# A change to a kernel

A Trainium2 kernel in raw Bass. Each change is traced through the code before it is run; then its result is given, and at the end why.

## The inputs

From the reference program:

~~~python
kernel_name = 'mk_cond_seq_d4_seqx_r4_57fb8c'
~~~

The reference program's inputs, by name, type and shape:

~~~text
x: float32 [2, 1024, 256]
cond_1024: float32 [2, 256]
L0_cond_Wm: float32 [256, 1536]
L0_cond_bm: float32 [1536]
L0_cond_Lam_re: float32 [64]
L0_cond_Lam_im: float32 [64]
L0_cond_B_re: float32 [64, 256]
L0_cond_B_im: float32 [64, 256]
L0_cond_C_re: float32 [256, 64]
L0_cond_C_im: float32 [256, 64]
L0_cond_D_diag: float32 [256]
L0_cond_log_step: float32 [64]
L0_cond_Wc: float32 [256, 512]
L0_cond_bc: float32 [512]
L0_cond_W1: float32 [256, 1024]
L0_cond_b1: float32 [1024]
L0_cond_W2: float32 [1024, 256]
L0_cond_b2: float32 [256]
L1_cond_norm1_w: float32 [256]
L1_cond_film1_w: float32 [256, 512]
L1_cond_film1_b: float32 [512]
L1_cond_q_w: float32 [256, 256]
L1_cond_q_b: float32 [256]
L1_cond_k_w: float32 [256, 256]
L1_cond_k_b: float32 [256]
L1_cond_v_w: float32 [256, 256]
L1_cond_v_b: float32 [256]
L1_cond_proj_w: float32 [256, 256]
L1_cond_proj_b: float32 [256]
L1_cond_norm2_w: float32 [256]
L1_cond_film2_w: float32 [256, 512]
L1_cond_film2_b: float32 [512]
L1_cond_mlp_w1: float32 [256, 1024]
L1_cond_mlp_b1: float32 [1024]
L1_cond_mlp_w2: float32 [1024, 256]
L1_cond_mlp_b2: float32 [256]
L2_cond_ln_g: float32 [256]
L2_cond_ln_b: float32 [256]
L2_cond_W1: float32 [256, 256]
L2_cond_b1: float32 [256]
L2_cond_W2: float32 [256, 8192]
L2_cond_b2: float32 [8192]
L3_cond_ln_g: float32 [256]
L3_cond_ln_b: float32 [256]
L3_cond_Wg: float32 [256, 256]
L3_cond_bg: float32 [256]
L3_cond_Wb: float32 [256, 256]
L3_cond_bb: float32 [256]
L3_cond_Wqkv: float32 [768, 256]
L3_cond_bqkv: float32 [768]
L3_cond_Wp: float32 [256, 256]
L3_cond_bp: float32 [256]
L3_cond_W1: float32 [1024, 256]
L3_cond_b1: float32 [1024]
L3_cond_W2: float32 [256, 1024]
L3_cond_b2: float32 [256]
~~~

## The kernel

This version passes the check below. Parts that the changes do not touch are left out, as marked.

~~~python
from contextlib import ExitStack
import numpy as np
import concourse.bass as bass
from concourse import mybir
F32 = mybir.dt.float32
BF16 = mybir.dt.bfloat16
F32R = mybir.dt.float32r
I32 = mybir.dt.int32
ALU = mybir.AluOpType
ACT = mybir.ActivationFunctionType
AX_X = mybir.AxisListType.X
P = 128
B, T, D = 2, 1024, 256
KB = D // P
NT = T // P
HALF = 512
NC = T // HALF
TPC = HALF // P
# ... lines 19 to 22 left out
HEADS, HD = 16, 16
GH = 4
NG = HEADS // GH
RANK = 8
# ... lines 27 to 29 left out
GCOL = 32
# ... lines 31 to 33 left out
NROW = 2
JJ = GH // NROW
HROW = P // NROW
KSTK = len(TERMS) * HD
NPART = 2
KFULL = KSTK + NPART
UNIT = GH * TPC
NUNIT = B * NG * NC
NMAX = NUNIT * UNIT
NSTEP = NUNIT * NT
LEAD = UNIT + 10
NRING = 3
NSLOT = 3
NPLACE = 5
NEB = 3
QJOBS = 2 * KB * NC
NPARTS = 4
NTURN = 3
CW = dict(shift_a=0, scale_a=2, gate_a=4, shift_ff=6, scale_ff=8, gate_ff=10, scale_c=12, shift_c=14,
          f1_scale=16, f1_shift=18, f2_scale=20, f2_shift=22, gamma=24, beta=26)
NCB = 28
# ... lines 55 to 82 left out
SCHED = [("nr", 0), ("nn", 0), ("gk", 0), ("ba", 0), ("n0", 0), ("sx", 1), ("bu", 0), ("gg", 0), ("sq", 1), ("cg", 0), ("as", 0), ("bu", 1), ("gr", 0), ("gg", 1),
# ... lines 84 to 90 left out
SCHED += FIRST[1:] + [("h0", 1)]
SCHED += [("qk", 0), ("lb", 0), ("att", 0), ("az", 0), ("n1", 1), ("ao", 0), ("qk", 1), ("pr", 0), ("pn", 0),
          ("att", 1), ("ws", 2), ("az", 1)]
SECOND = mlps(1, "n2", {0: [None, ("pr", 1), ("pn", 1)]},
              {NTILE: [("x2", 0)], NTILE + 1: [("a1", 0)], NTILE + 2: [("g", 0)], NTILE + 3: [("a2", 0)], NTILE + 4: [("f2", 0)],
               NTILE + 5: [("fn", 0)], NTILE + 7: [("n3", 0), ("qk3", 0), ("qk3", 1)],
               NTILE + 8: [("qk3", 2), ("qk3", 3)]})
SCHED += SECOND[:1] + [("ws", 3), ("ao", 1)] + SECOND[1:]
SCHED = [x for x in SCHED if x]
SCHED += [("x2", 1), ("qk3", 4), ("a1", 1), ("g", 1), ("qk3", 5), ("mx", 0), ("qk3", 6), ("mx", 1), ("a2", 1), ("mx", 2), ("mx", 3),
          ("f2", 1), ("qk3", 7), ("mx", 4), ("v3", 0), ("mx", 5), ("v3", 1), ("fn", 1), ("mx", 6), ("v3", 2), ("mx", 7), ("v3", 3),
# ... lines 102 to 114 stand in the diff
        EARLY += 1
assert ("tm", 0) in SCHED
SCHED += weave([("v3", TWO + j) for j in range(TWO)], [("mx", EARLY + j) for j in range(TWO)])
SCHED += [("mx", n) for n in range(EARLY + TWO, LEAD)]
AFTER = {SOLO + 2 * j + i: [(("p3a", "p3")[i], j)] for j in range(TWO - 1) for i in range(2)}
AFTER[SOLO + TWO - 1] += [("st", 0), ("end", 0), ("ea", 0)]
AFTER[SOLO + TWO] += [("eb", 0)]
AFTER[SOLO + TWO + 1] += [("hd", NUNIT - 2)]
AFTER[SOLO + TWO + 2] = [("hx", NUNIT - 2), ("p3a", TWO - 1)]
AFTER[SOLO + TWO + 3] = [("p3", TWO - 1), ("st", 1), ("ea", 1), ("eb", 1)]
AFTER[SOLO + TWO + 4] = [("p3a", TWO), ("p3", TWO)]
# ... lines 126 to 144 left out
def act_jobs(stage, b):
    if stage in ("n0", "m", "n1", "n2", "x2", "n3"):
        return turned(b, stage)
    if stage in ("ma", "mb"):
# ... lines 149 to 155 stand in the diff
        return [(b, "h" + stage[1], i // NF, i % NF)]
    if stage in ("wt", "wv"):
        return [(b, stage, i) for i in range(2)]
    if stage == "qk":
        return [(b, w, c, k) for w in "qk" for c in range(NC) for k in range(KB)]
    if stage in ("att", "az", "ao"):
# ... lines 162 to 175 left out
    if stage in ("a1", "a2"):
# ... lines 177 to 181 left out
    return act_jobs(stage, b) if stage in ("m", "ma", "mb", "n2", "u0", "u1") else []
def dve_jobs(stage, b):
# ... lines 184 to 186 left out
    if stage == "p3a":
        return [(b // TWO, "p3", b % TWO)]
    if stage in ("hd", "hx"):
        return [(b, stage)]
    if stage in ("d0", "d1"):
        b, i = divmod(b, NTILE)
        c, f = divmod(i, NF)
        return [(b, "w2" + stage[1], t) for t in range(c * TPC, (c + 1) * TPC)] if f == NF - 1 else []
    return [(b, "y0", j) for j in y0_tiles(stage)] if stage in ("ya", "y0") else []
def max_jobs(stage, n):
# ... lines 197 to 205 stand in the diff
def order(*stages):
    return {x: n for n, x in enumerate(x for x in SCHED if x[0] in stages)}
def evacuations(jobs):
    seen, out = [0, 0], []
    for _, tag, *_ in jobs:
        by_dve = int(tag in ("ad", "gc", "wt", "wv", "q", "k", "v1", "p", "o", "qk3", "v3", "f2"))
        seen[by_dve] += 1
        out.append((by_dve, seen[by_dve]))
    return out
def build(nc, I, out):
    AJ, DJ, SJ, MJ = number(act_jobs), number(dve_jobs), number(split_jobs), number(max_jobs)
# ... lines 217 to 225 left out
    with ctx:
        def sb(name, shape, dt=F32):
            return ctx.enter_context(nc.sbuf_tensor(name, shape, dt))
        def sem(name):
            return ctx.enter_context(nc.semaphore(name))
        with ExitStack() as halves:
            def half(name, n):
                return halves.enter_context(nc.sbuf_tensor(name, [P, n], F32R))
# ... lines 234 to 237 left out
        with ExitStack() as rounded:
            def at(name, start, shape):
                n = int(np.prod(shape[1:]))
                with ExitStack() as room:
                    if start:
                        room.enter_context(nc.sbuf_tensor(f"BEFORE_{name}", [P, start], F32))
                    return room.enter_context(nc.sbuf_tensor(name, shape, F32R))
            R0, XN0, WA0, C20 = 8192, 33024, 37120, 41216
            STKR = at("STKR", R0, [P, NPLACE * 4096])
            PARTS = [at(f"PARTS{u}", o, [P, 2, 2, HALF]) for u, o in enumerate((XN0, WA0))]
# ... lines 248 to 254 stand in the diff
            QKR = at("QKR", R0 + 8192, [P, 2, KB * T])
            KLR = at("KLR", R0 + 12288, [P, KB * T])
            PTR = at("PTR", R0 + 14336, [P, 2, NTURN, T])
        XT = sb("XT", [P, B, KB, T])
        W12 = sb("W12", [P, 2, KB * FF])
        R = sb("R", [P, 20736])
        X = sb("X", [P, B, NT, D])
        XN = sb("XN", [P, B, NT, D])
# ... lines 263 to 278 left out
        ident = sb("ident", [P, P])
        ST = sb("ST", [P, B, NT, 6])
        MV = sb("MV", [P, B, NT, 2])
# ... lines 282 to 287 stand in the diff
        RSM = sb("RSM", [P, B, NT])
        RVEC = sb("RVEC", [P, 1])
        SG = sb("SG", [P, 2])
# ... lines 291 to 301 left out
        NMC = sb("NMC", [P, UNIT])
# ... lines 303 to 349 left out
        STK = STKR[:, :].rearrange("p (s w j t) -> p s w j t", s=NPLACE, w=2, j=JJ)
        QS, KS = STK[:, :, 0], STK[:, :, 1]
        PB = R[:, 12288:16384].rearrange("p (s j q) -> p s j q", s=2, j=GH)
# ... lines 353 to 355 left out
        RS, RSR = C2[:, HALF:HALF + UNIT], C2[:, HALF + UNIT:HALF + 2 * UNIT]
# ... lines 357 to 360 left out
        PA = ctx.enter_context(nc.psum_tensor("PA", [P, 4, HALF], F32))
        PD = ctx.enter_context(nc.psum_tensor("PD", [P, 4, HALF], F32))
# ... lines 363 to 365 left out
        RECD = nc.dram_tensor("row_reciprocals", [GH, HALF], F32, kind="Internal").ap()
# ... lines 367 to 415 left out
        s_afull = sem("act_bank_full")
        s_aev = sem("act_bank_evacuated")
# ... lines 418 to 446 left out
        s_spill = [[sem(f"parts{b}_stored{u}") for u in range(NPARTS)] for b in range(B)]
        s_stack = [sem(f"group_stack_in{g}") for g in range(B * NG)]
# ... lines 449 to 454 stand in the diff
        s_pv = sem("pv_done")
        s_uo = sem("heads_out_copied")
        s_sumout = sem("row_sums_stored")
        s_sumin = sem("row_sums_spread")
        s_recip = sem("reciprocals_ready")
        s_recout = sem("reciprocals_stored")
# ... lines 461 to 468 left out
        def evacuated(e, *job):
            by_dve, n = AE[AJ[job]]
            e.wait_ge((s_aev, s_aevd)[by_dve], n)
        def slot(gg):
            return (NPLACE - 1, 0, 1)[gg % NSLOT]
        def nmrow_in(e, m):
            e.wait_ge(s_nmrow[m % 4], 16 * NPART * JJ * (m // 4 + 1))
        def qk3_job(j):
            return act_jobs("qk3", j)[0]
        def store_parts(e, j):
            b, _, side, c, k = qk3_job(j)
# ... lines 480 to 487 left out
        def heads_out_stored(e, m):
            gg, c = divmod(m, NC)
            b, g = divmod(gg, NG)
            e.wait_ge(s_hin[b][c], 16 * GH * (g + 1))
# ... lines 492 to 497 left out
        def _(sp):
# ... lines 499 to 531 left out
            for n in range(NLCH + 2):
                if n < NLCH:
                    if n >= 2:
                        sp.wait_ge(s_afull, AJ[(n - 2, "lr")] + 1)
# ... lines 536 to 565 left out
            sp.wait_ge(s_afull, AJ[(1, "h0", NC - 1, NF - 1)] + 1)
# ... lines 567 to 573 left out
            def stack(upto):
                nonlocal loaded
                while loaded < upto:
                    gg = loaded
                    b, g = divmod(gg, NG)
                    k, r = g // (NG // KB), (g * GH * HD) % P
                    if gg >= NSLOT:
                        sp.wait_ge(s_pv, (gg - NSLOT + 1) * NC * NT)
                    for j in range(k * 2 * NC, (k + 1) * 2 * NC):
                        parts_stored(sp, b * QJOBS + j)
                    for h in range(NROW):
                        for side in range(2):
                            rows = slice(h * HROW, h * HROW + KSTK)
                            sp.dma_start(STK[rows, slot(gg), side].bitcast(F32),
                                         DR[b, k, side, r:r + GH * HD].rearrange(
                                             "(j h d) n t -> h (d n) j t", j=JJ, h=NROW)[h]).then_inc(s_stack[gg], 16)
                    loaded += 1
            def ones_rows(gg):
                for h in range(NROW):
                    rows = slice(h * HROW + KSTK, h * HROW + KFULL)
                    sp.dma_start(KS[rows, slot(gg)].rearrange("s j t -> s (j t)").bitcast(F32), ONES[:, :].bitcast(F32)
                                 ).then_inc(s_onein[gg // 2], 16)
# ... lines 596 to 605 left out
            store(range(QJOBS // KB, QJOBS))
            ones_rows(1)
            stack(NSLOT)
# ... lines 609 to 620 stand in the diff
            done = done[:-1] + [(B - 1, NT - TPC, TPC // 2), (B - 1, NT - TPC // 2, TPC // 2)]
            for i, (b, t, n) in enumerate(done):
                sp.wait_ge(s_fin, i + 1)
                sp.dma_start(out[b, t * P:(t + n) * P, :].rearrange("(t p) d -> p t d", p=P), XN[:, b, t:t + n, :]
                             ).then_inc(s_out, 16)
            sp.wait_ge(s_out, 16 * len(done))
        @block.gpsimd
        def _(po):
# ... lines 629 to 634 stand in the diff
                             pattern=[[-1, P]], channel_multiplier=1).then_inc(s_const, 1)
            po.wait_ge(s_tin, 16)
            for b in range(B):
# ... lines 638 to 641 left out
            def link(i):
                cnt[0] += 1
                i.then_inc(s_gstep, 1)
                po.wait_ge(s_gstep, cnt[0])
# ... lines 646 to 661 left out
            def rstd(stage, b, eps, rms=False):
                for h in range(NC):
# ... lines 664 to 672 left out
                    po.tensor_tensor(RST[:, b, t], ve_, MHALF[:, t], ALU.pow).then_inc(s_rstd, 1)
# ... lines 674 to 707 left out
            def ada_rstd(_):
# ... lines 709 to 711 left out
                po.tensor_tensor(ADS[0:B, 9:10], ADS[0:B, 8:9], MHALF[0:B, 0:1], ALU.pow).then_inc(s_ada_rs, 1)
# ... lines 713 to 728 left out
            def normed(stage, eps, rms=False):
                return lambda b: rstd(stage, b, eps, rms)
# ... lines 731 to 748 left out
                    po.wait_ge(s_vp, 2 * a + 1)
                    po.memset(VP[a][:, :, :, HD:HD + 1], float(D) ** 0.5).then_inc(s_vp, 1)
            def qk3(j):
# ... lines 752 to 757 stand in the diff
                po.wait_ge(s_uo, m + 1)
                uo = UOS[m % 2]
# ... lines 760 to 765 stand in the diff
                for j in range(GH):
                    po.dma_start(SUMS[32 * j:32 * j + 32, :], RECD[j].partition_broadcast(32)).then_inc(s_recin, 16)
                if m >= 1:
                    heads_out_stored(po, m - 1)
# ... lines 770 to 775 stand in the diff
                                 ).then_inc(s_hin[b][c], 16)
            def step(n):
                m, kt = divmod(n, NT)
                if n == 0:
                    for b in range(B):
# ... lines 781 to 792 stand in the diff
            act.activation(TRIG, ARG, ACT.Sin).then_inc(s_trig, 1)
            def hidden_rows(i):
                if i == 1:
# ... lines 796 to 798 left out
            act.activation(COLB[:, :, :].rearrange("p n b -> p (n b)"), PD[:, 2, 0:NCB * B], ACT.Copy).then_inc(s_cbe, 1)
            seen = [0]
            def bank(*job):
                n = AJ[job]
                while AE[seen[0]][0]:
                    seen[0] += 1
                assert n == seen[0], (job, n, seen)
                seen[0] += 1
                act.wait_ge(s_afull, n + 1)
                return PA[:, n % 4, :]
            def full_bank(*job):
                n = AJ[job]
                act.wait_ge(s_afull, n + 1)
# ... lines 812 to 821 left out
            def first_rows(_):
                n = GCOL * len(GROUPS[0])
                act.wait_ge(s_rowf, 1)
                act.activation(GR[0][0:n], PD[0:n, 0, :], ACT.Copy).then_inc(s_rowe, 1)
# ... lines 826 to 841 left out
            def gate_rows(tag, u):
                def f(b):
                    act.activation(GB[:, b, u:u + 2, :].rearrange("p s d -> p (s d)"), bank(b, tag), ACT.Copy).then_inc(s_aev, 1)
                return f
            def grouped_rows(b):
                act.activation(GR[1], bank(b, "gr"), ACT.Copy).then_inc(s_aev, 1)
            def state_maps(b):
                act.activation(BA[:, :, :, :].rearrange("p s k n -> p (s k n)"), bank(b, "ba"), ACT.Copy).then_inc(s_aev, 1)
            def lr(n):
                if n >= 2:
                    act.wait_ge(s_lrst[n % 2], 16 * B * (n // 2))
                act.activation(LRO[:, n % 2, :], bank(n, "lr")[:, 0:LG], ACT.Copy).then_inc(s_aev, 1)
# ... lines 854 to 860 left out
            def high_weights(n):
# ... lines 862 to 867 left out
                act.activation(WH[layer][w], W12[:, w], ACT.Copy).then_inc(s_whigh, 1)
            def modulated_tile(stage, p, layer):
                def f(b):
                    if stage == "ma":
                        act.wait_ge(s_par, 2)
                    for job in act_jobs(stage, b):
                        q = p * KB + job[3]
                        dst = tile_to_split(layer, job)
                        act.activation(dst, bank(*job), ACT.Identity,
                                       bias=PAR[:, b, q + KB:q + KB + 1], scale=PAR[:, b, q:q + 1]).then_inc(s_aev, 1)
                return f
            def modulated(stage, p):
                def f(b):
                    if stage == "n0" and b == 0:
                        act.wait_ge(s_par, 1)
                    for h in range(NC):
                        for k in range(KB):
                            q = p * KB + k
                            act.activation(XT[:, b, k, h * HALF:(h + 1) * HALF], bank(b, stage, h, k), ACT.Identity,
                                           bias=PAR[:, b, q + KB:q + KB + 1], scale=PAR[:, b, q:q + 1]).then_inc(s_aev, 1)
                return f
            def copied(stage, dst, func=ACT.Copy):
                def f(b):
                    for h in range(NC):
                        for k in range(KB):
                            act.activation(dst(b)[:, k, h * HALF:(h + 1) * HALF], bank(b, stage, h, k), func).then_inc(s_aev, 1)
                return f
            def hidden(stage, func, bias, layer):
                def f(part):
                    for b, tag, c, f_ in act_jobs(stage, part):
                        dst = tile_to_split(layer, (b, tag, c, f_))
                        act.activation(dst, bank(b, tag, c, f_), func, bias=vec(bias, f_)).then_inc(s_aev, 1)
# ... lines 900 to 922 left out
            def qk3(j):
# ... lines 924 to 928 left out
            def rank_rows(tag, s):
                def f(b):
                    act.activation(Y8[:, s, :], bank(b, tag)[:, 0:QTOK], ACT.Copy).then_inc(s_aev, 1)
                return f
            def g(b):
# ... lines 934 to 939 stand in the diff
                    act.wait_ge(s_hn, m - 1)
                act.activation(UOS[m % 2], PA[:, 3, :], ACT.Copy).then_inc(s_uo, 1)
            def step(n):
                m, kt = divmod(n, NT)
                if n == 0:
                    act.wait_ge(s_afull, AJ[(1, "f2", TWO - 1)] + 1)
                if n >= 2:
                    act.wait_ge(s_pv, n - 1)
# ... lines 948 to 953 stand in the diff
                if n == NSTEP - 1:
                    copy_heads_out(NUNIT - 1)
            run({"ws": high_weights, "nr": first_rows, "nn": first_normalise, "sx": first_sums, "yn": second_normalise, "gg": gate_rows("gg", 0),
                 "gk": gate_rows("gk", 2), "gr": grouped_rows, "ba": state_maps, "lr": lr, "ad": hidden_rows, "n0": modulated("n0", PU),
                 "ma": modulated_tile("ma", PM, 0), "mb": modulated_tile("mb", PM, 0), "m": modulated_tile("m", PM, 0), "n1": modulated("n1", P1),
# ... lines 959 to 965 stand in the diff
            def row_columns(o, row):
                for k in range(KB):
                    m = pe.transpose(o[:, k * B:(k + 1) * B], row[:, k * P:(k + 1) * P], ident[0:B, 0:B])
# ... lines 969 to 991 left out
            cond_rows(PD[:, 0, :], 0).then_inc(s_rowf, 1)
            def first_columns(_):
                pe.wait_ge(s_rowe, 1)
                cond_columns(PD[:, 3, :], 0).then_inc(s_colf, 1)
# ... lines 996 to 998 left out
            def gates(b):
# ... lines 1000 to 1003 left out
                repeated_row(o[:, D:2 * D], b, "gate_ff", D).then_inc(s_afull, 1)
            def last_rows(b):
                if b == 0:
                    pe.wait_ge(s_ctxb, 1)
                repeated_row(abank(b, "gk"), b, "gamma", HALF).then_inc(s_afull, 1)
            def state_maps(b):
# ... lines 1010 to 1014 left out
                m.then_inc(s_afull, 1)
            def grouped_rows(b):
                pe.wait_ge(s_win[2], 16)
                cond_rows(abank(b, "gr"), 1).then_inc(s_afull, 1)
            def grouped_columns(b):
                evacuated(pe, b, "gr")
                cond_columns(abank(b, "gc"), 1).then_inc(s_afull, 1)
            def hidden_rows(i):
                if i == 0:
                    pe.wait_ge(s_ada, 1)
                    row_columns(abank(0, "ad", 0), TR[1]).then_inc(s_afull, 1)
                elif i == 1:
# ... lines 1027 to 1031 left out
                    m.then_inc(s_afull, 1)
                else:
                    pe.wait_ge(s_gelu, 1)
                    row_columns(abank(0, "ad", 2), TR[3]).then_inc(s_afull, 1)
            sa, sd = [0], [0]
            AORDER = list(AJ)
            hold = {"a": None, "d": d_banks_free}
            def bank(kind, jobs, seen, ps, ev, job, rows_):
                n = jobs[job]
                assert n == seen[0], (job, n, seen)
                seen[0] += 1
                if hold[kind]:
                    hold[kind]()
                    hold[kind] = None
                if n >= 4:
                    if kind == "a":
                        evacuated(pe, *AORDER[n - 4])
                    else:
                        pe.wait_ge(ev, n - 3)
                return ps[0:rows_, n % 4, :]
            def abank(*job, rows_=P):
                return bank("a", AJ, sa, PA, None, job, rows_)
            def dbank(*job, rows_=P):
                return bank("d", DJ, sd, PD, s_dev, job, rows_)
            def turn(stage, src, norm=None):
                def f(b):
                    for job in act_jobs(stage, b):
                        h, k = job[2:]
                        if k == 0:
                            if norm == "n0":
                                pe.wait_ge(s_xn0, FIRSTN_HALF[("nn", b, h)])
                            elif norm == "y0":
                                pe.wait_ge(s_xn0, FIRSTN_HALF[("yn", b, h)])
                            elif norm:
                                pe.wait_ge(s_xn, NORMED[(norm, b)] * NC + h + 1)
                            elif stage == "x2":
                                pe.wait_ge(s_dev, DJ[(b, "w21", (h + 1) * TPC - 1)] + 1)
                        o = abank(*job)
                        for t in range(TPC):
                            m = pe.transpose(o[:, t * P:(t + 1) * P], src(b)[:, h * TPC + t, k * P:(k + 1) * P], ident[:, :])
                        m.then_inc(s_afull, 1)
                return f
# ... lines 1074 to 1080 left out
            def lr(n):
# ... lines 1082 to 1088 left out
                m.then_inc(s_afull, 1)
# ... lines 1090 to 1112 left out
            def up(stage, layer, src):
                parts = [a.rearrange("p (k n) -> p k n", k=KB) for a in (WH[layer][0], WL[0])]
                def f(part):
                    pe.wait_ge(s_wh, 2 * layer + 1)
                    for b, tag, c, f_ in act_jobs(stage, part):
# ... lines 1118 to 1123 left out
                        m.then_inc(s_afull, 1)
# ... lines 1125 to 1151 left out
            def wt(b):
# ... lines 1153 to 1157 left out
                m.then_inc(s_afull, 1)
# ... lines 1159 to 1161 left out
                m.then_inc(s_afull, 1)
            def wv(b):
# ... lines 1164 to 1169 left out
                m.then_inc(s_afull, 1)
# ... lines 1171 to 1173 left out
                m.then_inc(s_afull, 1)
            def qk(b):
                pe.wait_ge(s_whalf, 2)
                terms = [(k, w, x) for k in range(KB) for w, x in TERMS]
                for name, weights in zip("qk", WQKV):
                    for c in range(NC):
                        pe.wait_ge(s_half1, (b * NC + c + 1) * KB)
                        for k in range(KB):
# ... lines 1182 to 1186 left out
                            m.then_inc(s_afull, 1)
# ... lines 1188 to 1198 left out
            def values(b, j):
# ... lines 1200 to 1208 left out
                m.then_inc(s_afull, 1)
            def probs_turn(b, t):
                pe.wait_ge(s_exp1, b * NT + t + 1)
                for s in range(2):
# ... lines 1213 to 1216 left out
                    m.then_inc(s_afull, 1)
            def times_v1(b, t):
# ... lines 1219 to 1225 left out
                m.then_inc(s_afull, 1)
            def att(stage):
                def f(b):
# ... lines 1229 to 1233 left out
                    if stage == "az":
                        hold["d"] = lambda: pe.wait_ge(s_exp1, (b + 1) * NT)
                return f
            def down(tag, src, s, ready):
                def f(b):
# ... lines 1239 to 1246 left out
                    m.then_inc(s_afull, 1)
# ... lines 1248 to 1252 left out
            def g(b):
# ... lines 1254 to 1256 left out
                for k in range(KB):
                    for j, o in enumerate(banks):
                        rows = slice(GCOL * j, GCOL * j + RANK)
                        m = pe.matmul(o[:, k * QTOK:(k + 1) * QTOK], LB[rows, b, 0, k * P:(k + 1) * P], Y8[rows, 0, :],
                                      start=True, stop=True)
                        if k == KB - 1:
                            m.then_inc(s_afull, 1)
            def f2(b):
                evacuated(pe, b, "a2")
                banks = [abank(b, "f2", j) for j in range(TWO)]
                for u in range(2):
                    for j, o in enumerate(banks):
                        rows = slice(GCOL * j, GCOL * j + RANK)
                        m = pe.matmul(o[:, u * D:(u + 1) * D], Y8[rows, 1, u * P:(u + 1) * P], LB[rows, b, 1, :],
                                      start=True, stop=True)
                        if u == 1:
                            m.then_inc(s_afull, 1)
            def qk3(j):
# ... lines 1275 to 1279 left out
            def v3(j):
# ... lines 1281 to 1287 left out
                m.then_inc(s_afull, 1)
            def pair_bank(*job):
                n = MJ[job]
                if n >= 2:
                    pe.wait_ge(s_mred, n - 1)
                return n % 2 * 2
            def maxpass(n):
                m, r = divmod(n, UNIT)
                gg, c = divmod(m, NC)
                jj, r = divmod(r, UNIT // JJ)
# ... lines 1298 to 1301 left out
                if n % (NC * UNIT) == 0:
                    pe.wait_ge(s_stack[gg], STACKED)
                q0 = c * HALF + t * P
                for h in range(NROW):
                    rows = slice(h * HROW, h * HROW + KSTK)
                    i = pe.matmul(PD[:, o + h, :], QS[rows, slot(gg), jj, q0:q0 + P],
                                  KS[rows, slot(gg), jj, kc * HALF:(kc + 1) * HALF], start=True, stop=True)
                i.then_inc(s_mfull, 1)
            def p3_ahead(part):
                b, j = divmod(part, TWO)
                n = DJ[(b, "p3", j)]
                heads_out_stored(pe, (B * NG - 2) * NC + j // (TWO // NC))
                pe.wait_ge(s_dev, n - 3)
                for u in range(2):
# ... lines 1316 to 1333 stand in the diff
                m, kt = divmod(step, NT)
                gg, c = divmod(m, NC)
                b, g_ = divmod(gg, NG)
                pe.wait_ge(s_exp3, (step + 1) * GH)
                if kt == 0 and m >= 1:
                    pe.wait_ge(s_uo, m)
                for j in range(GH):
                    i = pe.matmul(PA[32 * j:32 * j + 32, 3, :], VP[b][:, kt, g_ * GH + j, :], PB[:, step % 2, j, :],
                                  start=(kt == 0), stop=(kt == NT - 1))
                i.then_inc(s_pv, 1)
            def step(n):
                m, kt = divmod(n, NT)
                if n == 0:
                    pe.wait_ge(s_onein[0], 16 * NROW * 2)
                    pe.wait_ge(s_vp, 2 * B)
                    for n_ in range(sa[0] - 4, sa[0]):
                        evacuated(pe, *AORDER[n_])
                    nmrow_in(pe, 0)
# ... lines 1352 to 1361 stand in the diff
                    maxpass(x)
                if n + 1 < NSTEP:
                    if kt == NT - 1:
                        nmrow_in(pe, m + 1)
                        if m + 1 == 2 * NC:
                            pe.wait_ge(s_onein[1], 16 * NROW)
                    energy(n + 1, 0)
                    energy(n + 1, 1)
# ... lines 1370 to 1376 stand in the diff
            def heads_turned(m):
                pe.wait_ge(s_uo, m + 1)
                o = dbank(m, "hd")
                for t in range(TPC):
                    i = pe.transpose(o[:, t * P:(t + 1) * P], UOS[m % 2][:, t * P:(t + 1) * P], ident[:, :])
                i.then_inc(s_dfull, 1)
            def heads_back(m):
                pe.wait_ge(s_og, m - NUNIT + 3)
                o = dbank(m, "hx")
# ... lines 1386 to 1396 left out
            def p3_first(part):
                b, j = divmod(part, TWO)
                c = j // (TWO // NC)
                if b:
                    heads_out_stored(pe, (B * NG - 2) * NC + c)
                    pe.wait_ge(s_dev, DJ[(NUNIT - NC + c, "hx")] + 1)
                else:
                    heads_out_stored(pe, (NG - 1) * NC + c)
                held.append(dbank(b, "p3", j))
                p3_half(held[-1], b, j, 0)
            def p3(part):
                b, j = divmod(part, TWO)
                p3_half(held[-1], b, j, 1).then_inc(s_dfull, 1)
            run({"n0": turn("n0", lambda b: XN[:, b], "n0"), "ad": hidden_rows, "lr": lr, "bu": bu, "ya": y0("ya"), "y0": y0("y0"),
                 "gg": gates, "gk": last_rows, "nn": lambda b: None if b else first_columns(b), "ba": state_maps, "gr": grouped_rows, "gc": grouped_columns,
                 "ma": turn("ma", lambda b: XN[:, b], "y0"), "mb": turn("mb", lambda b: XN[:, b], "y0"),
                 "m": turn("m", lambda b: XN[:, b], "y0"), "u0": up("u0", 0, "m"), "d0": mlp_down("w20", "h0", 0),
                 "n1": turn("n1", lambda b: XN[:, b], "h0"), "wt": wt, "wv": wv, "qk": qk, "att": att("att"), "az": att("az"), "ao": att("ao"),
# ... lines 1415 to 1421 stand in the diff
        def _(ve):
            cnt = [0]
            def link(i):
                cnt[0] += 1
                i.then_inc(s_dstep, 1)
                ve.wait_ge(s_dstep, cnt[0])
# ... lines 1428 to 1528 left out
            ve.scalar_tensor_tensor(BX[:, 3, :], BX[:, 1, :], tm(UU), BX[:, 3, :], ALU.mult, ALU.subtract).then_inc(s_bx, 1)
# ... lines 1530 to 1545 left out
            def grouped_columns(b):
                cond_columns(bank_of(b, "gc"), 1).then_inc(s_aevd, 1)
# ... lines 1548 to 1596 left out
            def bank(*job, rows_=P):
                n = DJ[job]
                assert n == sd[0], (job, n, sd)
                sd[0] += 1
                ve.wait_ge(s_dfull, n + 1)
                return PD[0:rows_, n % 4, :]
# ... lines 1603 to 1608 left out
            def add_bank(b, tag, j, pre=None):
# ... lines 1610 to 1612 left out
                ve.tensor_tensor(x, pair(bank(b, tag, j)), x, ALU.add).then_inc(s_dev, 1)
# ... lines 1614 to 1621 left out
            def bu(part):
# ... lines 1623 to 1627 left out
                ve.tensor_tensor(T1, bank(b, "bu", c, 0), C2[:, q], ALU.mult).then_inc(s_dev, 1)
                ve.tensor_tensor(T2, bank(b, "bu", c, 1), S2[:, q], ALU.mult).then_inc(s_dev, 1)
# ... lines 1630 to 1642 left out
            def low_weights(n):
                layer, w = divmod(n, 2)
                ve.wait_ge(s_whigh, n + 1)
                ve.tensor_tensor(WL[w], W12[:, w], WH[layer][w], ALU.subtract).then_inc(s_wh, 1)
            def split(stage):
                def f(part):
                    for job in split_jobs(stage, part):
# ... lines 1650 to 1663 left out
                        ve.tensor_tensor(lo, src, hi, ALU.subtract).then_inc(s_split, 1)
                return f
            def d0(part):
                for b, _, t in dve_jobs("d0", part):
# ... lines 1668 to 1670 left out
                    ve.tensor_tensor(y, bank(b, "w20", t)[:, 0:D], GB[:, b, GF, :], ALU.mult).then_inc(s_dev, 1)
# ... lines 1672 to 1675 left out
            def d1(part):
                for b, _, t in dve_jobs("d1", part):
                    ve.wait_ge(s_pre, PRE[("pr", b)] * NC + t // TPC + 1)
                    x = X[:, b, t, :]
                    ve.tensor_tensor(x, bank(b, "w21", t)[:, 0:D], x, ALU.add).then_inc(s_dev, 1)
# ... lines 1681 to 1689 left out
            def bank_of(*job):
                n = AJ[job]
                ve.wait_ge(s_afull, n + 1)
# ... lines 1693 to 1697 left out
            def wv(b):
# ... lines 1699 to 1701 left out
                ve.tensor_tensor(low, o, high.bitcast(F32), ALU.subtract).then_inc(s_aevd, 1)
# ... lines 1703 to 1707 left out
            def weight_halves(_):
                ve.wait_ge(s_wain, 32)
                for w in range(2):
                    high, low = WQKV[w]
                    link(ve.tensor_copy(high, WA[:, w]))
                    ve.tensor_tensor(low, WA[:, w], high.bitcast(F32), ALU.subtract).then_inc(s_whalf, 1)
            def tile_halves(b):
                for _, tag, h, k in turned(b, "n1"):
# ... lines 1716 to 1719 left out
                    ve.tensor_tensor(low, tile, high.bitcast(F32), ALU.subtract).then_inc(s_half1, 1)
# ... lines 1721 to 1725 left out
            def qk(b):
                for i, (name, dst) in enumerate((("q", QT), ("k", KT))):
                    for c in range(NC):
                        for k in range(KB):
# ... lines 1730 to 1732 left out
                            ve.scalar_tensor_tensor(low, bank_of(b, name, c, k), VEC[:, bias:bias + 1], high.bitcast(F32),
                                                    ALU.add, ALU.subtract).then_inc(s_aevd, 1)
            def values(b, j):
# ... lines 1736 to 1738 left out
                ve.tensor_tensor(V[1][:, two(j), :], o, V[0][:, two(j), :].bitcast(F32), ALU.subtract).then_inc(s_aevd, 1)
            def probs_low(b, t):
                for s in range(2):
                    high, low = (PTR[:, x, t % NTURN, s * HALF:(s + 1) * HALF] for x in range(2))
                    ve.wait_ge(s_ph, (b * NT + t) * 2 + s + 1)
                    ve.tensor_tensor(low, bank_of(b, "p", t, s), high.bitcast(F32), ALU.subtract).then_inc(s_aevd, 1)
# ... lines 1745 to 1759 left out
            def f2(b):
                for j in range(TWO):
                    n = AJ[(b, "f2", j)]
                    ve.wait_ge(s_afull, n + 1)
                    x = X[:, b, two(j), :]
                    ve.tensor_tensor(x, pair(PA[:, n % 4, :]), x, ALU.add).then_inc(s_aevd, 1)
                stats(b, lambda h: evacuated(ve, b, "f2", 2 * h + 1))
            def qk3(j):
# ... lines 1768 to 1772 left out
                ve.scalar_tensor_tensor(low, PA[:, n % 4, :], VEC[:, bias:bias + 1], high.bitcast(F32), ALU.add,
                                        ALU.subtract).then_inc(s_aevd, 1)
            def v3(j):
# ... lines 1776 to 1779 left out
                ve.wait_ge(s_afull, n + 1)
# ... lines 1781 to 1785 left out
            def pair_bank(*job):
                n = MJ[job]
                ve.wait_ge(s_mfull, n + 1)
                return n % 2 * 2
            def reduce_max(n):
                m, r = divmod(n, UNIT)
                jj, r = divmod(r, UNIT // JJ)
                t, kc = divmod(r, NC)
                o = pair_bank("max", n)
                out = NMX[:, m % 2, kc, jj * NROW * TPC + t:(jj + 1) * NROW * TPC:TPC]
# ... lines 1796 to 1819 stand in the diff
                if m == NUNIT - 1:
                    ve.wait_ge(s_dfull, DJ[(m - 1, "hx")] + 1)
                ve.tensor_tensor(
                    OG[:, :, P - GH * HD:].rearrange("p t (h d) -> p t h d", h=GH),
                    o.rearrange("p (t h c) -> p t h c", t=TPC, h=GH)[:, :, :, 0:HD],
                    RC[:, :].rearrange("p (t h) -> p t h", t=TPC).unsqueeze(3).to_broadcast([P, TPC, GH, HD]),
                    ALU.mult).then_inc(s_og, 1)
                ve.wait_ge(s_og, m - NUNIT + 3)
                ve.sem_inc(s_dev, 1)
            def heads_back(m):
                c = m % NC
                rows = slice(P - GH * HD, P)
                ve.tensor_copy(XT[rows, B - 1, KB - 1, c * HALF:(c + 1) * HALF], bank(m, "hx")[rows, :]).then_inc(s_dev, 1)
            def p3(part):
                b, j = divmod(part, TWO)
                add_bank(b, "p3", j, ("f2", b))
            def last_stats(part):
                b, h = divmod(part, NC)
                ve.wait_ge(s_dev, DJ[(b, "p3", 2 * h + 1)] + 1)
                stats(b, lambda h: None, [h])
            def end_scaled(part):
                b, h = divmod(part, NC)
                tiles = range(h * TPC, (h + 1) * TPC)
                ve.wait_ge(s_stats, BY_DVE[("end", b)] * NC + h + 1)
# ... lines 1844 to 1849 left out
            def end_sum(part):
                b, h = divmod(part, NC)
                ve.wait_ge(s_rstd, NORM[("end", b)] * NC + h + 1)
                for t in range(h * TPC, (h + 1) * TPC):
                    i = ve.scalar_tensor_tensor(XN[:, b, t, :], XN[:, b, t, :], RST[:, b, t:t + 1], X[:, b, t, :],
# ... lines 1855 to 1858 left out
            run({"ws": low_weights, "pn": lambda b: normalise("pr", b, False),
                  "cg": gated_maps, "as": ada_stats, "an": ada_normalise, "ad": hidden_rows, "gc": grouped_columns, "bu": bu,
                 "ya": y0("ya"), "y0": y0("y0"), "ma": split("ma"), "mb": split("mb"), "m": split("m"), "n2": split("n2"), "u0": split("u0"),
# ... lines 1862 to 1868 stand in the diff
    from concourse.bass_utils import run_bass_kernel_spmd as _run
    g = {k: np.asarray(v) for k, v in inputs.items()}
# ... lines 1871 to 1916 left out
~~~

## The check

Each version is built for the chip and then run in the instruction-level simulator with its race detector on. The run must end, and the outputs must be finite and agree with the reference within bounds. A version can fail by a data race, a semaphore race, a deadlock, NaN or inf, wrong values, a read of memory that it has not written, or a refusal by the build. The simulator fills memory that was never written with NaN and refuses most reads of bytes that still belong to an earlier tile.

## Change 1, to the kernel above

~~~diff
--- before.py
+++ after.py
@@ -46,6 +46,8 @@
 NSLOT = 3
 NPLACE = 5
 NEB = 3
+PIECES = (1, 1, 2, 2)
+NEXP = sum(PIECES)
 QJOBS = 2 * KB * NC
 NPARTS = 4
 NTURN = 3
@@ -102,13 +104,15 @@
           ("mx", 8), ("n3", 1)]
 EARLY = 9
 def turn_step(m):
-    return NT * m + (UNIT - LEAD) // 2 + 1
+    return NT * m + (UNIT - LEAD) // 2 + 2
 TURN = {turn_step(m): m for m in range(1, NUNIT)}
-SOLO = turn_step(NUNIT - 1) + 1
+SOLO = turn_step(NUNIT - 1)
 for j in range(QJOBS):
     SCHED += [("qk3", QJOBS + j), ("mx", EARLY)]
     EARLY += 1
-    if EARLY >= UNIT + 2 and ("tm", 0) not in SCHED:
+    if EARLY == UNIT + 1:
+        SCHED.append(("th", 0))
+    if EARLY >= UNIT + 3 and ("tm", 0) not in SCHED:
         SCHED.append(("tm", 0))
     elif j % 2 and j < QJOBS - 1:
         SCHED.append(("mx", EARLY))
@@ -149,7 +153,7 @@
         return turned(b, "m")[:KB] if stage == "ma" else turned(b, "m")[KB:]
     if stage == "ad":
         return [(0, "ad", b)]
-    if stage in ("gg", "ba", "gr", "gc", "gk", "lr"):
+    if stage in ("gg", "ba", "gr", "gc", "gk", "lr", "tm"):
         return [(b, stage)]
     if stage in ("u0", "u1"):
         b, i = divmod(b, NTILE)
@@ -197,9 +201,13 @@
     if stage == "mx":
         return [("max", n)]
     if stage == "step":
-        turn = [("turn", TURN[n])] if n in TURN else []
-        return turn + [("max", LEAD + 2 * n + i) for i in range(2) if LEAD + 2 * n + i < NMAX]
-    return [("turn", n)] if stage == "tm" else []
+        return [("max", LEAD + 2 * n + i) for i in range(2) if LEAD + 2 * n + i < NMAX]
+    return []
+def piece(j, u):
+    return slice(u * (HALF // PIECES[j]), (u + 1) * (HALF // PIECES[j]))
+def pieces_through(e, u):
+    step, j = divmod(e, GH)
+    return NEXP * step + sum(PIECES[:j]) + u + 1
 def number(jobs_of):
     jobs = [j for stage, b in SCHED for j in jobs_of(stage, b)]
     return {j: n for n, j in enumerate(jobs)}
@@ -248,7 +256,7 @@
             WAR = at("WAR", WA0, [P, 4, KB, D])
             C2R = at("C2R", C20, [P, T])
             S2R = at("S2R", C20 + T, [P, T])
-            NMT = at("NMT", C20, [UNIT, NPART, P])
+            NMT = at("NMT", C20, [NPART * UNIT, P])
             ONES = at("ONES", C20 + NPART * P, [P, 32])
             VR = at("VR", R0, [P, 2, NT * D])
             QLR = at("QLR", R0 + 6144, [P, KB * T])
@@ -282,6 +290,8 @@
         VE = sb("VE", [P, B, NT])
         RST = sb("RST", [P, B, NT])
         MHALF = sb("MHALF", [P, NT])
+        MONE = sb("MONE", [P, UNIT])
+        NMP = sb("NMP", [P, NPART * UNIT], F32R)
         NM = sb("NM", [P, NT])
         NMS = sb("NMS", [P, B, NT])
         SM = sb("SM", [P, B, NT])
@@ -449,6 +459,10 @@
         s_mfull = sem("maxpass_full")
         s_mred = sem("maxpass_reduced")
         s_nmc = sem("negmax_joined")
+        s_nmh = sem("negmax_high_ready")
+        s_nml = sem("negmax_low_ready")
+        s_nmf = sem("negmax_turned_full")
+        s_nmt = sem("negmax_turned_copied")
         s_nmrow = [sem(f"negmax_rows{m % 4}") for m in range(4)]
         s_efull = sem("energy_full")
         s_exp3 = sem("probs3_ready")
@@ -609,12 +623,15 @@
             ones_rows(2)
             for m in range(NUNIT):
                 gg, c = divmod(m, NC)
-                sp.wait_ge(s_mred, MJ[("turn", m)] + 1)
+                if m:
+                    sp.wait_ge(s_nmt, m)
+                else:
+                    evacuated(sp, 0, "tm")
                 for jj in range(JJ):
                     for s in range(NPART):
+                        r = s * UNIT + jj * NROW * TPC
                         sp.dma_start(QS[KSTK + s:P:HROW, slot(gg), jj, c * HALF:(c + 1) * HALF].bitcast(F32),
-                                     NMT[jj * NROW * TPC:(jj + 1) * NROW * TPC, s, :].bitcast(F32)
-                                     ).then_inc(s_nmrow[m % 4], 16)
+                                     NMT[r:r + NROW * TPC, :].bitcast(F32)).then_inc(s_nmrow[m % 4], 16)
                 if c == 0 and gg >= 1 and gg + 2 < B * NG:
                     stack(gg + 3)
             done = [(b, c * TPC, TPC) for b in range(B) for c in range(NC)]
@@ -629,6 +646,7 @@
             po.memset(CTX[:, :, :], 0.0).then_inc(s_ctxz, 1)
             po.memset(ident[:, :], 0.0).then_inc(s_const, 1)
             po.memset(MHALF[:, :], -0.5).then_inc(s_const, 1)
+            po.memset(MONE[:, :], -1.0)
             po.memset(HIDC[:, :, :], 0.0).then_inc(s_hidz, 1)
             po.wait_ge(s_const, 2)
             po.affine_select(out=ident[:, :], in_=ident[:, :], compare_op=ALU.not_equal, fill=1.0, base=0,
@@ -752,6 +770,10 @@
                 if j >= QJOBS:
                     evacuated(po, *qk3_job(j))
                     store_parts(po, j)
+            def max_low(m):
+                po.wait_ge(s_nmh, m + 1)
+                po.tensor_tensor(NMP[:, UNIT:].bitcast(F32), NMC[:, :], NMP[:, 0:UNIT].bitcast(F32), ALU.subtract
+                                 ).then_inc(s_nml, 1)
             def heads_out(m):
                 gg, c = divmod(m, NC)
                 b, g = divmod(gg, NG)
@@ -760,6 +782,8 @@
                 po.dma_start(SUMD, uo[HD:P:32, :]).then_inc(s_sumout, 16)
                 po.wait_ge(s_sumout, 16 * (m + 1))
                 po.dma_start(RS, SUMD.rearrange("j (a x) -> (j a) x", x=UNIT)).then_inc(s_sumin, 16)
+                po.wait_ge(s_sumin, 16 * (m + 1))
+                po.tensor_tensor(RSR, RS, MONE[:, :], ALU.pow).then_inc(s_recip, 1)
                 po.wait_ge(s_recip, m + 1)
                 po.dma_start(RECD.rearrange("j (a x) -> (j a) x", x=UNIT), RSR).then_inc(s_recout, 16)
                 po.wait_ge(s_recout, 16 * (m + 1))
@@ -770,6 +794,8 @@
                 po.wait_ge(s_recin, 16 * GH * (m + 1))
                 po.tensor_tensor(HN, uo, SUMS, ALU.mult).then_inc(s_hn, 1)
                 po.wait_ge(s_hn, m + 1)
+                if m + 2 < NUNIT:
+                    max_low(m + 2)
                 for j in range(GH):
                     k, r = divmod((g * GH + j) * HD, P)
                     po.dma_start(XT[r:r + HD, b, k, c * HALF:(c + 1) * HALF], HN[32 * j:32 * j + HD, :]
@@ -781,12 +807,14 @@
                         po.wait_ge(s_xn, (NORMED[("f2", b)] + 1) * NC)
                         for t in range(NT):
                             prebias(b, t, BC[:, BP3, :])
+                        if b == 0:
+                            max_low(1)
                 if kt == 0 and 1 <= m < NUNIT - 1:
                     heads_out(m - 1)
             run({"nn": lambda b: None if b else first_rstd("n0", b), "sx": first_sums, "sq": first_squares, "bg": gated_bias, "as": ada_rstd, "gb": last_norm_rows, "bu": bu, "y0": lambda b: first_rstd("y0", b),
                  "d0": prebias_in_mlp(0, lambda b: BG[:, b, :]), "h0": normed("h0", 1e-6, rms=True), "att": att,
                  "pr": normed("pr", 1e-6, rms=True), "d1": prebias_in_mlp(1, lambda b: BC[:, MB2, :]), "x2": x2,
-                 "f2": normed("f2", 1e-5), "qk3": qk3, "step": step, "end": normed("end", 1e-5)})
+                 "f2": normed("f2", 1e-5), "qk3": qk3, "tm": max_low, "step": step, "end": normed("end", 1e-5)})
         @block.scalar
         def _(act):
             act.wait_ge(s_ang, 1)
@@ -934,6 +962,16 @@
                 for j in range(P // GCOL):
                     act.activation(GT[:, :, j * QTOK:(j + 1) * QTOK], bank(b, "g", j).rearrange("p (k t) -> p k t", k=KB),
                                    ACT.Gelu).then_inc(s_aev, 1)
+            def max_high(m):
+                act.wait_ge(s_nmc, m + 1)
+                act.activation(NMP[:, 0:UNIT], NMC[:, :], ACT.Copy).then_inc(s_nmh, 1)
+            def first_max_turned(m):
+                act.activation(NMT[:, :], bank(m, "tm")[0:NPART * UNIT, 0:P], ACT.Copy).then_inc(s_aev, 1)
+            def max_turned(n):
+                m = TURN[n]
+                act.wait_ge(s_nmf, m)
+                nmrow_in(act, m - 1)
+                act.activation(NMT[:, :], PA[0:NPART * UNIT, (n * GH) % NEB, 0:P], ACT.Copy).then_inc(s_nmt, 1)
             def copy_heads_out(m):
                 act.wait_ge(s_pv, (m + 1) * NT)
                 if m >= 2:
@@ -948,9 +986,15 @@
                 for j in range(GH):
                     if j == 3 and kt == 0 and m >= 1:
                         copy_heads_out(m - 1)
+                    if j == 3 and n in TURN:
+                        max_turned(n)
+                    if j == 3 and n + 1 in TURN:
+                        max_high(TURN[n + 1])
                     e = n * GH + j
-                    act.wait_ge(s_efull, e + 1)
-                    act.activation(PB[:, n % 2, j, :], PA[:, e % NEB, :], ACT.Exp).then_inc(s_exp3, 1)
+                    for u in range(PIECES[j]):
+                        act.wait_ge(s_efull, pieces_through(e, u))
+                        act.activation(PB[:, n % 2, j, piece(j, u)], PA[:, e % NEB, piece(j, u)], ACT.Exp
+                                       ).then_inc(s_exp3, 1)
                 if n == NSTEP - 1:
                     copy_heads_out(NUNIT - 1)
             run({"ws": high_weights, "nr": first_rows, "nn": first_normalise, "sx": first_sums, "yn": second_normalise, "gg": gate_rows("gg", 0),
@@ -959,7 +1003,7 @@
                  "n2": modulated_tile("n2", P2, 1), "n3": modulated("n3", P3),
                  "u0": hidden("u0", ACT.Gelu_apprx_tanh, "b1", 0), "u1": hidden("u1", ACT.Gelu, "mb1", 1),
                  "qk": qk, "att": att("att"), "az": att("az"), "x2": copied("x2", lambda b: X2T[b]), "a1": rank_rows("a1", 0), "a2": rank_rows("a2", 1),
-                 "g": g, "qk3": qk3, "step": step})
+                 "g": g, "qk3": qk3, "th": max_high, "tm": first_max_turned, "step": step})
             assert all(by_dve for by_dve, _ in AE[seen[0]:])
         @block.tensor
         def _(pe):
@@ -1316,25 +1360,35 @@
                     t = 2 * j + u
                     pe.matmul(PD[:, n % 4, u * D:(u + 1) * D], XT[:, b, 0, t * P:(t + 1) * P], WP3[:, 0, :],
                               start=(u == 0), stop=False)
-            def turn_max(m):
-                pe.wait_ge(s_nmc, m + 1)
-                o = pair_bank("turn", m)
-                pe.transpose(PD[0:UNIT, o, 0:P], NMC[:, :], ident[:, :]).then_inc(s_mfull, 1)
+            def turn_max(m, o):
+                pe.wait_ge(s_nml, m + 1)
+                return pe.transpose(o[0:NPART * UNIT, 0:P], NMP[:, :].bitcast(F32), ident[:, :])
+            def first_turn(m):
+                turn_max(m, abank(m, "tm")).then_inc(s_afull, 1)
+            def turn_in_step(n):
+                e = n * GH
+                pe.wait_ge(s_exp3, pieces_through(e, PIECES[0] - 1))
+                turn_max(TURN[n], PA[:, e % NEB, :]).then_inc(s_nmf, 1)
             def energy(step, j):
                 m, kt = divmod(step, NT)
                 gg, c = divmod(m, NC)
                 jj, h = divmod(j, NROW)
                 e = step * GH + j
-                if e >= NEB:
-                    pe.wait_ge(s_exp3, e - NEB + 1)
                 rows = slice(h * HROW, h * HROW + KFULL)
-                pe.matmul(PA[:, e % NEB, :], KS[rows, slot(gg), jj, kt * P:(kt + 1) * P],
-                          QS[rows, slot(gg), jj, c * HALF:(c + 1) * HALF], start=True, stop=True).then_inc(s_efull, 1)
+                if j == 3 and step in TURN:
+                    pe.wait_ge(s_nmt, TURN[step])
+                for u in range(PIECES[j]):
+                    if e >= NEB:
+                        before = PIECES[(e - NEB) % GH]
+                        pe.wait_ge(s_exp3, pieces_through(e - NEB, before - 1 if before != PIECES[j] else u))
+                    q = slice(c * HALF + piece(j, u).start, c * HALF + piece(j, u).stop)
+                    pe.matmul(PA[:, e % NEB, piece(j, u)], KS[rows, slot(gg), jj, kt * P:(kt + 1) * P],
+                              QS[rows, slot(gg), jj, q], start=True, stop=True).then_inc(s_efull, 1)
             def times_v(step):
                 m, kt = divmod(step, NT)
                 gg, c = divmod(m, NC)
                 b, g_ = divmod(gg, NG)
-                pe.wait_ge(s_exp3, (step + 1) * GH)
+                pe.wait_ge(s_exp3, (step + 1) * NEXP)
                 if kt == 0 and m >= 1:
                     pe.wait_ge(s_uo, m)
                 for j in range(GH):
@@ -1352,10 +1406,10 @@
                     energy(0, 0)
                     energy(0, 1)
                 energy(n, 2)
+                if n in TURN:
+                    turn_in_step(n)
                 if n >= 1:
                     times_v(n - 1)
-                if n in TURN:
-                    turn_max(TURN[n])
                 energy(n, 3)
                 more = [x for tag, x in max_jobs("step", n) if tag == "max"]
                 for x in more[:1]:
@@ -1370,7 +1424,7 @@
                 for x in more[1:]:
                     maxpass(x)
                 if n == SOLO - 1:
-                    hold["d"] = lambda: pe.wait_ge(s_mred, len(MJ))
+                    hold["d"] = lambda: pe.wait_ge(s_mred, NMAX)
                 if n == NSTEP - 1:
                     p3_ahead(2 * TWO - 2)
                     times_v(n)
@@ -1415,7 +1469,7 @@
                  "n2": turn("n2", lambda b: XN[:, b], "pr"), "u1": up("u1", 1, "n2"), "d1": mlp_down("w21", "h1", 1),
                  "x2": turn("x2", lambda b: X[:, b]), "a1": down("a1", lambda b: X2T[b], 0, turned_ready), "g": g,
                  "a2": down("a2", lambda b: GT, 1, gelu_ready), "f2": f2,
-                 "n3": turn("n3", lambda b: XN[:, b], "f2"), "qk3": qk3, "v3": v3, "mx": maxpass, "tm": turn_max,
+                 "n3": turn("n3", lambda b: XN[:, b], "f2"), "qk3": qk3, "v3": v3, "mx": maxpass, "tm": first_turn,
                  "step": step, "hd": heads_turned, "hx": heads_back, "p3k": p3_ahead, "p3a": p3_first, "p3": p3})
             assert sa[0] == len(AJ) and sd[0] == len(DJ)
         @block.vector
@@ -1796,24 +1850,12 @@
                 ve.tensor_reduce(out, PD[:, o:o + NROW, :], axis=AX_X, op=ALU.max, negate=True).then_inc(s_mred, 1)
                 if n % UNIT == UNIT - 1:
                     ve.wait_ge(s_mred, MJ[("max", n)] + 1)
+                    if m:
+                        ve.wait_ge(s_nml, m)
                     ve.tensor_tensor(NMC[:, :], NMX[:, m % 2, 0, :], NMX[:, m % 2, 1, :], ALU.min).then_inc(s_nmc, 1)
-            def turned_max(m):
-                o = PD[0:UNIT, pair_bank("turn", m), 0:P]
-                if m >= 1:
-                    nmrow_in(ve, m - 1)
-                link(ve.tensor_copy(NMT[:, 0, :], o))
-                ve.tensor_tensor(NMT[:, 1, :], o, NMT[:, 0, :], ALU.subtract).then_inc(s_mred, 1)
-            def row_reciprocals(m):
-                ve.wait_ge(s_sumin, 16 * (m + 1))
-                if m >= 1:
-                    ve.wait_ge(s_recout, 16 * m)
-                ve.reciprocal(RSR, RS).then_inc(s_recip, 1)
             def step(n):
-                m, kt = divmod(n, NT)
-                for tag, x in max_jobs("step", n):
-                    (turned_max if tag == "turn" else reduce_max)(x)
-                if kt == 5 and 1 <= m < NUNIT - 1:
-                    row_reciprocals(m - 1)
+                for _, x in max_jobs("step", n):
+                    reduce_max(x)
             def heads_turned(m):
                 o = bank(m, "hd")
                 link(ve.reciprocal(RC[:, :], o.rearrange("p (n c) -> p n c", c=32)[:, :, HD]))
@@ -1862,7 +1904,7 @@
                  "u1": split("u1"), "d0": d0, "h0": h0, "lb": lb, "wt": wt, "wh": weight_halves, "wv": wv, "n1": tile_halves, "qk": qk, "att": att("att"), "az": att("az"),
                  "ao": att("ao"), "pr": pr, "d1": d1,
                  "f2": f2, "fn": lambda b: normalise("f2", b, True), "qk3": qk3, "v3": v3, "mx": reduce_max,
-                 "tm": turned_max, "step": step, "hd": heads_turned, "hx": heads_back, "p3": p3, "st": last_stats, "ea": end_scaled, "eb": end_sum})
+                 "step": step, "hd": heads_turned, "hx": heads_back, "p3": p3, "st": last_stats, "ea": end_scaled, "eb": end_sum})
             assert sd[0] == len(DJ)
 def kernel(**inputs):
     import concourse.bacc as _bacc
~~~

### Trace

**Step 1. Hunks in order.**
- Constants: `PIECES = (1, 1, 2, 2)`, `NEXP = 6`.
- Schedule: `turn_step` is one later, `SOLO` is redefined, and `("th", 0)` is new.
- `act_jobs` gains "tm"; `max_jobs` loses its turns; `piece` and `pieces_through` are new.
- `NMT` becomes `[32, 128]`; `MONE`, `NMP` and four semaphores are added.
- SP: the wait moves to `s_nmt` or `evacuated`, with new source rows.
- Pool: `MONE` memset, `max_low`, and `RSR` by `ALU.pow`.
- ACT: `max_high`, `first_max_turned`, `max_turned`, and exp in pieces over PA banks 0 to 2.
- PE: the turn moves from PD to PA; energy runs in pieces; new `s_exp3` counts; `hold["d"]` uses `NMAX`.
- DVE: `turned_max` and `row_reciprocals` go; the `NMC` write gains an `s_nml` wait.

**Step 2. Schedule.** `turn_step(m)` = 8m + (16-26)//2 + 2 = 8m-3. `SOLO` = 117, and the old form gave 116+1 = 117. The early loop starts at 9. At j=5 `EARLY` becomes 17, so "th" is appended, then mx 17. At j=6 it becomes 19, so "tm" is appended; it ends at 20. mx 15, the last pass of unit 0, comes at j=4, before both. `MJ` now holds 256 max jobs, so `s_mred >= NMAX` is reachable. The last passes fall at step 114.

**Step 3. The "tm" job.** `evacuations` does not list "tm", so it counts on `s_aev`, and `first_max_turned` increments that. PE's `abank(m, "tm")` waits for the job four places back. The later job on that bank waits for "tm" through `evacuated`. ACT's `bank` skips DVE jobs and meets "tm" in order. The numbering agrees.

**Step 4. Data path of the negative maxima.** `NMC` column jj*8+h*4+t goes to `NMP` columns 0..15 (high) and 16..31 (low). The transpose gives 32 rows. SP reads `r = s * UNIT + jj * NROW * TPC`, eight rows of 128, into two partitions of 512, so s=0 is high and s=1 low. The high part is already rounded, the low part is rounded by ACT's write of `NMT`, and the transpose runs in F32. `NMT` ends at C20+128 and `ONES` starts at C20+256. Values are right.

**Step 5. Reuse of NMC, NMP, NMT.** Can DVE overwrite `NMC` early? For unit m it waits `s_nml >= m`; `max_low(m-1)` itself waited for `s_nmh >= m`, so both readers are done. Can `max_high(m)` overwrite `NMP` under the transpose? ACT ran `act.wait_ge(s_nmf, m)` for the previous turn, or the `s_afull` wait inside `bank` for turn 0. For `NMT`, `nmrow_in(act, m - 1)` waits for all four DMAs of the previous unit.

**Step 6. Deadlock.** Unit m's maxima end where 27+2n = 16m+15, so n = 8m-6. `max_high(m)` is at ACT step 8m-4 and the turn at 8m-3. For m=1: DVE at step 2, ACT at step 4, PE at step 5. Pool runs `max_low(1)` in its step 0 before the b=1 prebias, which only p3 of the second batch needs among the printed readers. For m=2, `max_low` sits in `heads_out(0)` at Pool step 8, held until ACT step 12; PE needs it at step 13. For m=15 it is in `heads_out(13)`, and `m + 2 < NUNIT` holds.

In step 8m-3 PE writes the turn after exp (n,0). ACT copies it at j=3, and `energy(n,3)` waits `s_nmt`. Its bank is (4n+3)%3 = (4n)%3, the turn's bank. `times_v(n-1)` needs only exp of step n-1. No cycle appears.

**Step 7. Pool reciprocals.** `s_sumin` is waited before the pow, `s_recip` after, and `s_recout` before the next use of `RSR`. `MONE`'s memset has no increment of its own. Does its Pool reader cross cores? Memset and pow cover the same partitions, so each core reads what it wrote itself; the GPSIMD page warns of partitions written by a different core. Many waited Pool instructions lie between as well.

**Step 8. Counts of the pieces.** Steps increment `s_efull` 1, 1, 2, 2. `pieces_through(e, u)` for step 0 gives 1, 2, 3, 4, 5, 6; for step 5, 31 to 36. `times_v` waits 6(step+1). These agree with both producers.

**Step 9. Pieces inside one bank.** Take step 0, j=2, e=2, bank 2. PE issues two matmuls: `PA[:, 2, 0:256]` raises `s_efull` to 3, then `PA[:, 2, 256:512]` raises it to 4. There is no wait between them, since e < NEB. ACT runs `act.wait_ge(s_efull, pieces_through(e, u))` with value 3 and then reads `PA[:, 2, 0:256]`.

What keeps that read apart from the second matmul's write to the same bank and all four quadrants? Value 3 says only that the first half is complete. Nothing makes PE hold the second half until the exp ends, and nothing makes ACT wait for 4 before the first exp. Columns are disjoint, so no value is overwritten; `start=True` on the second piece clears bits, not data. Yet the Trainium skill's PSUM page states that a TensorE write and a ScalarE read of one bank and quadrant at once raise `PSUM_COLLISION`, disjoint columns included, and that guarding goes by bank, not address.

**Step 10. The other direction.** For j=2, `before = PIECES[3]` = 2 equals `PIECES[2]`, so the wait uses u. At step 1, e=6, bank 0: u=0 waits for `pieces_through(3, 0)` = 5. Then PE writes columns 0..255 of bank 0 while ACT may be reading 256..511 for e=3, piece 1, whose completion is 6. Here too the accesses are unordered within one bank. A middle trip, step 60, e=242, bank 2, waits for `pieces_through(239, 0)` = 359 while exp 360 reads that bank. The last step repeats it. In the kernel above, one efull count and one exp3 count covered the whole bank, so the pieces created this overlap.

**Step 11. Operands and space.** Pool touches only SBUF; `[0:32, 0:P]` starts at partition 0; the added SBUF is a few hundred bytes per partition. Nothing there is refused.

**Step 12. Weighing.** Numbering, reuse, deadlock order and values hold in the printed lines. The fault found is steps 9 and 10: PE writes one half of a PA bank while ACT reads the other, with no semaphore between, from the first step on. The numbers would still agree if bank conflicts at disjoint columns were left unchecked, which is the main doubt. The expected first failure is a PSUM bank conflict between `energy` and the exp pieces.

Verdict before the run: it fails with a data race (chance of passing: 39 in 100).

### Result

The version failed with a data race.

~~~text
PsumBankConflict: PSUM bank conflict (core 0): Activation READ(PA) and the earlier PE WRITE(PA) both use PSUM bank 2, partitions 0-31, and nothing orders them: the earlier instruction is PE instruction #2651 and engine Activation is only synchronized with PE instructions through #2650.
Prior Instruction I-6782 :  PE Matmult out=[dt.float32@PA_set+1280:[[2048, 128], [1, 256]]] in=[dt.float32r@STKR_set+17664:[[20480, 50], [1, 256]], dt.float32r@STKR_set+19456:[[20480, 50], [1, 128]]] start_tensor_calc=True stop_tensor_calc=True tile_size=(64, 128) tile_position=(0, 0)  update:S[energy_full]++1
Current Instruction I-1662 : ACT Activation wait:S[energy_full]>=3 out=[dt.float32@R_set+13312:[[20736, 128], [1, 256]]] in=[dt.float32@PA_set+1024:[[2048, 128], [1, 256]], 0, 1, 0] func=ActivationFunctionType.Exp  update:S[probs3_ready]++1
~~~

## Trying a fix

Steps 9 and 10 found this. PE #2651 is the second piece of `energy(0, 2)`, at `PA_set+1280`; the `Exp` reading `PA_set+1024` waits only for `energy_full` 3, through #2650. Both use bank 2. Reader and writer each need whole-bank waits; `PIECES` can stay.

~~~diff
--- before.py
+++ after.py
@@ -993,5 +993,5 @@
                     e = n * GH + j
                     for u in range(PIECES[j]):
-                        act.wait_ge(s_efull, pieces_through(e, u))
+                        act.wait_ge(s_efull, pieces_through(e, PIECES[j] - 1))
                         act.activation(PB[:, n % 2, j, piece(j, u)], PA[:, e % NEB, piece(j, u)], ACT.Exp
                                        ).then_inc(s_exp3, 1)
@@ -1381,5 +1381,5 @@
                     if e >= NEB:
                         before = PIECES[(e - NEB) % GH]
-                        pe.wait_ge(s_exp3, pieces_through(e - NEB, before - 1 if before != PIECES[j] else u))
+                        pe.wait_ge(s_exp3, pieces_through(e - NEB, before - 1))
                     q = slice(c * HALF + piece(j, u).start, c * HALF + piece(j, u).stop)
                     pe.matmul(PA[:, e % NEB, piece(j, u)], KS[rows, slot(gg), jj, kt * P:(kt + 1) * P],
~~~

The first `Exp` of a bank now follows every matmul piece there, and the first refill follows every `Exp` of the job three places back. Increments and totals stay. No cycle arises: both pieces of `energy(n, 2)` need only exps of step n-1, which need energies already issued before them. The turned maxima already wait for a whole bank. The remaining risk is a second fault hidden behind this early stop, such as the unsignalled `MONE` memset or the new user of `NMT`. Chance of passing: 80 in 100.

The patched version passed the check.

The run confirms that the two whole-bank waits suffice in the simulator; the patched version was not run on a chip. The patch cures the fault: every `PIECES` increment and the turned maxima stay. It gives up the overlap of one column half's exp with the other half's matmul, in either direction, which one bank cannot allow. Neither hunk was tested alone. The feared faults with `MONE` and `NMT` did not show.

## Why change 1 failed

The deciding rule, from the Trainium skill's PSUM page, keeps two engines apart by bank and quadrant. Before the change, `act.wait_ge(s_efull, e + 1)` followed the bank's only matmul, and `e - NEB + 1` its only exp.

A run on a chip could go wrong too: the page measured collision errors and mostly wrong reads at disjoint columns. Whether the two overlap in time on a chip was not measured.

The trace in hindsight. Steps 9 and 10 decided it, and their values hold on a recount: `pieces_through(3, 0)` is 5, and at step 60 e=242 waits for 359 while exp 360 reads bank 2. The reverse direction, seen from PE, arises only for j=2. For j=3 the job three places back has a single piece, so that wait already covered its bank.

The first result settles the doubt in step 12: disjoint columns are checked. The patched version keeps the new turn, `max_low`, the Pool reciprocals and the piece counts, which supports steps 2 to 8 in the simulator. Step 2's count to 20 uses the `EARLY += 1` printed right after the schedule hunk, and step 6's prebias remark covers only printed readers.

To carry over. When a PSUM bank's write and read are split into column pieces with finer semaphore counts, check that no two engines can access the same bank and quadrant at the same time, whichever pieces they touch and whether they read or write.
